# A change to a kernel

A Trainium2 kernel in raw Bass. Each change is traced through the code before it is run; then its result is given, and at the end why.

## The inputs

From the reference program:

~~~python
kernel_name = 'mk_adj_resnorm_d1_adj_r2_6e13eb'
_drawn_inputs = setup_inputs
def setup_inputs(seed: int=0):
    np.random.seed(seed)
    _w = jnp.asarray
    def _rec_inputs():
        import jax
        import jax.numpy as jnp
        _gk = jax.random.key(seed)
        x = -0.0002928 + 1 * jax.random.normal(jax.random.fold_in(_gk, 1), (4096, 256), jnp.float32)
        _a = jax.random.bernoulli(jax.random.fold_in(_gk, 2), 0.000976562, (4096, 4096))
        _a = jnp.logical_or(_a, jnp.swapaxes(_a, -1, -2))
        _a = jnp.logical_or(_a, jnp.eye(4096, dtype=bool))
        adj = _a.astype(jnp.int32)
        return (x, adj)
    x, adj = _rec_inputs()
    def _L0_gnn_setup():
        import jax, jax.numpy as jnp
        import numpy as np
        N = 4096
        IN_F = 256
        OUT_F = 256
        ALPHA = 0.2
        NEG_INF = -9000000000000000.0
        key = jax.random.key(seed)
        k1, k2, k3, k4, k5 = jax.random.split(key, 5)
        x = jax.random.normal(k1, (N, IN_F), dtype=jnp.float32)
        adj = jax.random.randint(k2, (N, N), 0, 2, dtype=jnp.int32)
        W = jax.random.normal(k3, (OUT_F, IN_F), dtype=jnp.float32) / np.sqrt(IN_F)
        a1 = jax.random.normal(k4, (OUT_F,), dtype=jnp.float32) / np.sqrt(2 * OUT_F)
        a2 = jax.random.normal(k5, (OUT_F,), dtype=jnp.float32) / np.sqrt(2 * OUT_F)
        return {'x': x, 'adj': adj, 'W': W, 'a1': a1, 'a2': a2}
    _L0_gnn_all = _L0_gnn_setup()
    _L0_gnn_in = {k: v for k, v in _L0_gnn_all.items() if k in ('W', 'a1', 'a2')}
    del _L0_gnn_all
    return {'x': x, 'adj': adj, 'L0_gnn_W': _L0_gnn_in['W'], 'L0_gnn_a1': _L0_gnn_in['a1'], 'L0_gnn_a2': _L0_gnn_in['a2']}
def setup_inputs(seed=0):
    import zlib
    import numpy as np
    out = dict(_drawn_inputs(seed))
    spreads = {}
    factors = {}
    for name, (base, spread) in spreads.items():
        noise = np.random.default_rng([zlib.crc32(name.encode()), seed]).standard_normal(out[name].shape)
        drawn = base * np.exp(spread * noise) if base else spread * noise
        out[name] = jnp.asarray(drawn.astype(out[name].dtype))
    for name, factor in factors.items():
        out[name] = (out[name] * factor).astype(out[name].dtype)
    return out
~~~

## The kernel

This version passes the check below.

~~~python
import concourse.bass as bass
from concourse import mybir
from contextlib import ExitStack
fp32 = mybir.dt.float32
fp16 = mybir.dt.float16
bf16 = mybir.dt.bfloat16
i32 = mybir.dt.int32
ALU = mybir.AluOpType
ACT = mybir.ActivationFunctionType
AX = mybir.AxisListType
P = 128
ALPHA = 0.2
R = 4.0
BIG = 2.0 ** 62
SHIFT = 10.0
EPS = 1e-5
HTOP = 2.0 ** 14
BANK = 512
PERIOD = 6
def gat_layer(nc, x, adj, W, a1, a2, out):
    N, F = x.shape
    NT = N // P
    KB = F // P
    NH = 2
    HC = N // NH
    NC = 4
    CC = N // NC
    CB = CC // P
    RC = 3
    HG = CC // F
    NG = NT // HG
    NS = NC - 1
    LOOPS = (NT - 3) // PERIOD
    PEELED = range(LOOPS * PERIOD + 1, NT)
    adj_v = adj.rearrange("(t p) (h c) -> t p h c", p=P, h=NH)
    x_v = x.rearrange("(t p) f -> p t f", p=P)
    out_v = out.rearrange("(t p) f -> t p f", p=P)
    ctx = ExitStack()
    with ctx:
        def sb(name, shape, dt):
            return ctx.enter_context(nc.sbuf_tensor(name, shape, dt))
        def sem(name):
            return ctx.enter_context(nc.semaphore(name))
        x_sb = sb("x_sb", [P, NT, F], fp32)
        h_hi = sb("h_hi", [P, NT, F], fp16)
        h_lo = sb("h_lo", [P, NT, F], fp16)
        h_full = sb("h_full", [P, CB, F], fp32)
        d_row = sb("d_row", [P, N], fp32)
        s_col = sb("s_col", [P, NT], fp32)
        ident = sb("ident", [P, P], fp32)
        ones = sb("ones", [P, P], fp32)
        half = sb("half", [P, 1], fp32)
        w_sb = sb("w_sb", [P, KB, F], fp32)
        wT = sb("wT", [P, KB, F], fp32)
        a12 = sb("a12", [P, KB, 2], fp32)
        w12 = sb("w12", [P, KB, 2], fp32)
        d_col = sb("d_col", [P, NT], fp32)
        xT = sb("xT", [P, KB, N], fp32)
        mags = sb("mags", [P, NG + 1], fp32)
        mag2 = sb("mag2", [P, 2], fp32)
        top2 = sb("top2", [P, 2], fp32)
        bound = sb("bound", [P, 1], fp32)
        pow2 = sb("pow2", [P, 1], fp32)
        rpow2 = sb("rpow2", [P, 1], fp32)
        sigma = sb("sigma", [P, 1], fp32)
        adj_sb = sb("adj_sb", [P, 2 * NH, HC], i32)
        w = sb("w", [P, 2, N], fp32)
        half_ring = RC * CC // 2
        e_full = xT[:, 0, 0:CC]
        e_hi = xT[:, 0, CC:CC + half_ring].bitcast(fp16).rearrange("p (r c) -> p r c", r=RC)
        e_lo = xT[:, 1, 0:half_ring].bitcast(fp16).rearrange("p (r c) -> p r c", r=RC)
        wmax = sb("wmax", [P, 2, NH], fp32)
        negmax = sb("negmax", [P, 2], fp32)
        den = sb("den", [P, 3, NH], fp32)
        dsum = sb("dsum", [P, 2], fp32)
        rden = sb("rden", [P, 2], fp32)
        y = sb("y", [P, 2, F], fp32)
        stats = sb("stats", [P, 2, 6], fp32)
        mv = sb("mv", [P, 2, 2], fp32)
        veps = sb("veps", [P, 2], fp32)
        rstd = sb("rstd", [P, 2], fp32)
        o_sb = sb("o_sb", [P, 2, F], fp32)
        diag = w[:, 1, :].rearrange("p (t q) -> p t q", t=NT)
        tp = [ctx.enter_context(nc.psum_tensor(f"tp{r}", [P, CC], fp32)) for r in range(RC)]
        acc = [ctx.enter_context(nc.psum_tensor(f"acc{r}", [P, BANK], fp32)) for r in range(2)]
        w_in = sem("w_in")
        a_in = sem("a_in")
        x_in = [sem(f"x_in{g}") for g in range(NG)]
        consts = sem("consts")
        const_step = sem("const_step")
        wT_ready = sem("wT_ready")
        wT_copied = sem("wT_copied")
        w12_ready = sem("w12_ready")
        w12_copied = sem("w12_copied")
        xT_ready = sem("xT_ready")
        xT_even = sem("xT_even")
        xT_odd = sem("xT_odd")
        sd_ready = sem("sd_ready")
        sd_copied = sem("sd_copied")
        diag_done = sem("diag_done")
        drow_ready = sem("drow_ready")
        drow_copied = sem("drow_copied")
        mag_step = sem("mag_step")
        mag_ready = sem("mag_ready")
        top_ready = sem("top_ready")
        sigma_ready = sem("sigma_ready")
        h_ready = sem("h_ready")
        hhi_done = sem("hhi_done")
        hlo_done = sem("hlo_done")
        adj_in = [sem(f"adj_in{r}") for r in range(2 * NH)]
        u_done = sem("u_done")
        relu_done = sem("relu_done")
        v_done = sem("v_done")
        negmax_done = sem("negmax_done")
        exp_done = sem("exp_done")
        tp_done = sem("tp_done")
        hi_done = sem("hi_done")
        lo_done = sem("lo_done")
        prod_done = sem("prod_done")
        dve_step = sem("dve_step")
        y_done = sem("y_done")
        mv_done = sem("mv_done")
        veps_done = sem("veps_done")
        rstd_done = sem("rstd_done")
        norm_done = sem("norm_done")
        stored = [sem(f"stored{r}") for r in range(2)]
        block = ctx.enter_context(nc.Block())
        @block.sync
        def _(sp):
            sp.dma_start(w_sb[:], W.rearrange("(b p) k -> p b k", p=P)).then_inc(w_in, 16)
            with nc.allow_non_contiguous_dma(reason="2 x 256 numbers"):
                sp.dma_start(a12[:, :, 0], a1.rearrange("(b p) -> p b", p=P)).then_inc(a_in, 16)
                sp.dma_start(a12[:, :, 1], a2.rearrange("(b p) -> p b", p=P)).then_inc(a_in, 16)
            for g in range(NG):
                ts = slice(g * HG, (g + 1) * HG)
                sp.dma_start(x_sb[:, ts, :], x_v[:, ts, :]).then_inc(x_in[g], 16)
            def load(i, c, ring_used=True):
                for h in range(NH):
                    if ring_used:
                        sp.wait_ge(v_done, NH * PERIOD * i + NH * (c - 2) + h + 1)
                    r = NH * (c % 2) + h
                    sp.dma_start(adj_sb[:, r, :], adj_v[PERIOD * i + c, :, h, :]).then_inc(adj_in[r], 16)
            def store(i, c):
                sp.wait_ge(norm_done, PERIOD * i + c + 1)
                sp.dma_start(out_v[PERIOD * i + c, :, :], o_sb[:, c % 2, :]).then_inc(stored[c % 2], 16)
            load(0, 0, False)
            load(0, 1, False)
            load(0, 2)
            load(0, 3)
            with sp.Fori(0, LOOPS) as i:
                for c in range(1, PERIOD + 1):
                    load(i, c + 3)
                    store(i, c - 1)
            for t in PEELED:
                if t + 3 < NT:
                    load(0, t + 3)
                store(0, t - 1)
            store(0, NT - 1)
            for r in range(2):
                sp.wait_ge(stored[r], 16 * (NT // 2))
        @block.gpsimd
        def _(pool):
            nc.gpsimd.memset(ident[:], 0.0).then_inc(const_step, 1)
            pool.wait_ge(const_step, 1)
            nc.gpsimd.affine_select(out=ident[:], in_=ident[:], compare_op=ALU.not_equal, fill=1.0, base=0,
                                    pattern=[[-1, P]], channel_multiplier=1).then_inc(consts, 1)
            nc.gpsimd.memset(ones[:], 1.0).then_inc(consts, 1)
            nc.gpsimd.memset(half[:], -0.5).then_inc(consts, 1)
            pool.wait_ge(mag_ready, 1)
            nc.gpsimd.partition_all_reduce(top2[:], mag2[:], P, bass.bass_isa.ReduceOp.max).then_inc(top_ready, 1)
            def normalise(i, c, ring_used=True):
                r = c % 2
                pool.wait_ge(mv_done, PERIOD * i + c + 1)
                nc.gpsimd.nop(nofuse=True)
                nc.gpsimd.tensor_scalar(veps[:, r:r + 1], mv[:, r, 1:2], 1.0, EPS,
                                        ALU.mult, ALU.add).then_inc(veps_done, 1)
                pool.wait_ge(veps_done, PERIOD * i + c + 1)
                nc.gpsimd.tensor_tensor(rstd[:, r:r + 1], veps[:, r:r + 1], half[:],
                                        ALU.pow).then_inc(rstd_done, 1)
                pool.wait_ge(rstd_done, PERIOD * i + c + 1)
                if ring_used:
                    pool.wait_ge(stored[r], 16 * (PERIOD // 2) * i + 16 * (c // 2))
                nc.gpsimd.nop(nofuse=True)
                nc.gpsimd.tensor_scalar(o_sb[:, r, :], y[:, r, :], mv[:, r, 0:1], rstd[:, r:r + 1],
                                        ALU.subtract, ALU.mult).then_inc(norm_done, 1)
            for t in range(2):
                normalise(0, t, False)
            with pool.Fori(0, LOOPS) as i:
                for c in range(2, PERIOD + 2):
                    normalise(i, c)
            for t in range(LOOPS * PERIOD + 2, NT):
                normalise(0, t)
        @block.scalar
        def _(act):
            for g in range(1, NG, 2):
                act.wait_ge(xT_ready, g + 1)
                nc.scalar.copy(xT[:, :, g * HG * P:(g + 1) * HG * P],
                               tp[g % RC][:].rearrange("p (b n) -> p b n", b=KB)).then_inc(xT_odd, 1)
            for c in range(NC):
                act.wait_ge(drow_ready, c + 1)
                nc.scalar.activation(d_row[:, c * CC:(c + 1) * CC], tp[(NG + c) % RC][:], ACT.Copy,
                                     scale=(1 - ALPHA) / BIG).then_inc(drow_copied, 1)
            def relu(i, c, h, ring_used=True):
                if ring_used:
                    act.wait_ge(tp_done, NC * PERIOD * i + NC * (c - 2) + 2 * h + 2)
                    nc.scalar.nop(nofuse=True)
                nc.scalar.activation(w[:, c % 2, h * HC:(h + 1) * HC], d_row[:, h * HC:(h + 1) * HC], ACT.Relu,
                                     bias=s_col[:, bass.ds(PERIOD * i + c, 1)], scale=R).then_inc(relu_done, 1)
            def expo(i, c, h, ring_used=True):
                if h == 0:
                    act.wait_ge(negmax_done, PERIOD * i + c + 1)
                    if ring_used:
                        act.wait_ge(y_done, PERIOD * i + c - 2)
                v = w[:, c % 2, h * HC:(h + 1) * HC]
                nc.scalar.activation(v, v, ACT.Exp, bias=negmax[:, c % 2:c % 2 + 1], scale=BIG / R,
                                     accum_out=den[:, c % 3, h:h + 1]).then_inc(exp_done, 1)
            def high(i, c, k, ring_used=True):
                act.wait_ge(tp_done, NC * PERIOD * i + NC * c + k + 1)
                r = (NC * c + k) % RC
                if k == NC - 1:
                    if ring_used:
                        act.wait_ge(prod_done, NC * PERIOD * i + NC * c)
                    nc.scalar.copy(e_full, tp[r][:]).then_inc(hi_done, 1)
                else:
                    if ring_used:
                        act.wait_ge(prod_done, NC * PERIOD * i + NC * c + k - RC + 1)
                    nc.scalar.copy(e_hi[:, r, :], tp[r][:]).then_inc(hi_done, 1)
            act.wait_ge(drow_copied, NC)
            act.wait_ge(sd_copied, 2)
            relu(0, 0, 0, False)
            relu(0, 0, 1, False)
            relu(0, 1, 0, False)
            relu(0, 1, 1, False)
            act.wait_ge(sigma_ready, 1)
            for g in range(NG):
                act.wait_ge(h_ready, g + 1)
                nc.scalar.activation(h_hi[:, g * HG:(g + 1) * HG, :],
                                     tp[(NG + NC + g) % RC][:].rearrange("p (t f) -> p t f", t=HG),
                                     ACT.Copy, scale=sigma[:, 0:1]).then_inc(hhi_done, 1)
                if g == 2:
                    expo(0, 0, 0, False)
                if g == 4:
                    expo(0, 0, 1, False)
            def tile(i, c):
                t = c if type(i) is int else None
                high(i, c, 0, t != 0)
                if t is None or t + 2 < NT:
                    relu(i, c + 2, 0)
                high(i, c, 1, t != 0)
                if t is None or t + 1 < NT:
                    expo(i, c + 1, 0, t is None or t >= 2)
                high(i, c, 2, t != 0)
                if t is None or t + 1 < NT:
                    expo(i, c + 1, 1)
                high(i, c, 3, t != 0)
                if t is None or t + 2 < NT:
                    relu(i, c + 2, 1)
            tile(0, 0)
            tile(0, 1)
            for t in range(2, PERIOD + 1):
                tile(0, t)
            with act.Fori(1, LOOPS) as i:
                for c in range(1, PERIOD + 1):
                    tile(i, c)
            for t in PEELED:
                tile(0, t)
        @block.vector
        def _(dve):
            dve.wait_ge(wT_ready, 1)
            nc.vector.tensor_copy(wT[:], tp[0][:, 0:KB * F].rearrange("p (b f) -> p b f", b=KB)
                                  ).then_inc(wT_copied, 1)
            dve.wait_ge(w12_ready, 1)
            nc.vector.tensor_copy(w12[:], acc[0][:, 0:2 * KB].rearrange("p (b f) -> p b f", b=KB)
                                  ).then_inc(w12_copied, 1)
            for g in range(NG):
                dve.wait_ge(x_in[g], 16)
                nc.vector.tensor_reduce(mags[:, g:g + 1], x_sb[:, g * HG:(g + 1) * HG, :], AX.XY, ALU.max,
                                        apply_absolute_value=True).then_inc(mag_step, 1)
                if g % 2 == 0:
                    dve.wait_ge(xT_ready, g + 1)
                    nc.vector.tensor_copy(xT[:, :, g * HG * P:(g + 1) * HG * P],
                                          tp[g % RC][:].rearrange("p (b n) -> p b n", b=KB)
                                          ).then_inc(xT_even, 1)
            dve.wait_ge(sd_ready, 1)
            sd = acc[1][:, 0:2 * NT].rearrange("p (t k) -> p t k", k=2)
            nc.vector.tensor_copy(d_col[:], sd[:, :, 1]).then_inc(sd_copied, 1)
            nc.vector.tensor_scalar(s_col[:], sd[:, :, 0], R * (1 - ALPHA) / BIG, None, ALU.mult
                                    ).then_inc(sd_copied, 1)
            dve.wait_ge(sd_copied, 1)
            dve.wait_ge(consts, 3)
            nc.vector.tensor_tensor(diag, ident[:].unsqueeze(1).broadcast_to([P, NT, P]),
                                    d_col[:].unsqueeze(2).broadcast_to([P, NT, P]), ALU.mult
                                    ).then_inc(diag_done, 1)
            nc.vector.tensor_reduce(mag2[:, 1:2], w_sb[:], AX.XY, ALU.max,
                                    apply_absolute_value=True).then_inc(mag_step, 1)
            dve.wait_ge(mag_step, NG + 1)
            nc.vector.tensor_reduce(mag2[:, 0:1], mags[:, 0:NG], AX.X, ALU.max).then_inc(mag_ready, 1)
            dve.wait_ge(top_ready, 1)
            nc.vector.tensor_scalar(bound[:], top2[:, 0:1], top2[:, 1:2], float(F), ALU.mult, ALU.mult
                                    ).then_inc(mag_step, 1)
            dve.wait_ge(mag_step, NG + 2)
            nc.vector.tensor_scalar(rpow2[:], bound[:], 1e-30, None, ALU.max).then_inc(mag_step, 1)
            dve.wait_ge(mag_step, NG + 3)
            nc.vector.tensor_scalar(pow2[:].bitcast(i32), rpow2[:].bitcast(i32), 0x7F800000, None,
                                    ALU.bitwise_and).then_inc(mag_step, 1)
            dve.wait_ge(mag_step, NG + 4)
            nc.vector.reciprocal(rpow2[:], pow2[:]).then_inc(mag_step, 1)
            dve.wait_ge(mag_step, NG + 5)
            nc.vector.tensor_scalar(sigma[:], rpow2[:], HTOP, None, ALU.mult).then_inc(sigma_ready, 1)
            def edges(i, c, h):
                r = NH * (c % 2) + h
                dve.wait_ge(adj_in[r], 16 * (PERIOD // 2) * i + 16 * (c // 2 + 1))
                nc.vector.scalar_tensor_tensor(
                    out=adj_sb[:, r, :].bitcast(fp32), in0=adj_sb[:, r, :], scalar=0.0,
                    in1=d_row[:, h * HC:(h + 1) * HC], op0=ALU.is_equal, op1=ALU.subtract).then_inc(u_done, 1)
            def scores(i, c, h):
                r = NH * (c % 2) + h
                dve.wait_ge(u_done, NH * PERIOD * i + NH * c + h + 1)
                dve.wait_ge(relu_done, NH * PERIOD * i + NH * c + h + 1)
                if h:
                    dve.wait_ge(v_done, NH * PERIOD * i + NH * c + h)
                nc.vector.nop(nofuse=True)
                v = w[:, c % 2, h * HC:(h + 1) * HC]
                nc.vector.tensor_tensor_reduce(
                    out=v, in0=v, in1=adj_sb[:, r, :].bitcast(fp32), scale=1.0,
                    scalar=(wmax[:, c % 2, h - 1:h] if h else -3e38), op0=ALU.subtract, op1=ALU.max,
                    accum_out=wmax[:, c % 2, h:h + 1]).then_inc(v_done, 1)
            def row_max(i, c, ring_used=True):
                dve.wait_ge(v_done, NH * PERIOD * i + NH * (c + 1))
                if ring_used:
                    dve.wait_ge(exp_done, NH * PERIOD * i + NH * (c - 1))
                nc.vector.tensor_scalar(negmax[:, c % 2:c % 2 + 1], wmax[:, c % 2, NH - 1:NH], -BIG / R, SHIFT,
                                        ALU.mult, ALU.add).then_inc(negmax_done, 1)
            def low(i, c, k):
                dve.wait_ge(hi_done, NC * PERIOD * i + NC * c + k + 1)
                r = (NC * c + k) % RC
                nc.vector.tensor_tensor(e_lo[:, r, :], tp[r][:], e_hi[:, r, :], ALU.subtract
                                        ).then_inc(lo_done, 1)
            def residual(i, c, ring_used=True):
                r = c % 2
                step = 3 * PERIOD * i + 3 * c
                dve.wait_ge(prod_done, NC * PERIOD * i + NC * (c + 1))
                nc.vector.tensor_scalar(dsum[:, r:r + 1], den[:, c % 3, 0:1], den[:, c % 3, 1:2], sigma[:, 0:1],
                                        ALU.add, ALU.mult).then_inc(dve_step, 1)
                dve.wait_ge(dve_step, step + 1)
                nc.vector.reciprocal(rden[:, r:r + 1], dsum[:, r:r + 1]).then_inc(dve_step, 1)
                dve.wait_ge(dve_step, step + 2)
                if ring_used:
                    dve.wait_ge(norm_done, PERIOD * i + c - 1)
                nc.vector.scalar_tensor_tensor(
                    out=y[:, r, :], in0=acc[r][:, 0:F], scalar=rden[:, r:r + 1],
                    in1=x_sb[:, bass.ds(PERIOD * i + c, 1), :].rearrange("p t f -> p (t f)"),
                    op0=ALU.mult, op1=ALU.add).then_inc(y_done, 1)
                dve.wait_ge(y_done, PERIOD * i + c + 1)
                nc.vector.bn_stats(stats[:, r, :], y[:, r, :]).then_inc(dve_step, 1)
                dve.wait_ge(dve_step, step + 3)
                nc.vector.nop(nofuse=True)
                nc.vector.bn_aggr(mv[:, r, :], stats[:, r, :]).then_inc(mv_done, 1)
            dve.wait_ge(drow_copied, NC)
            edges(0, 0, 0)
            edges(0, 0, 1)
            scores(0, 0, 0)
            scores(0, 0, 1)
            row_max(0, 0, False)
            edges(0, 1, 0)
            scores(0, 1, 0)
            edges(0, 1, 1)
            for g in range(NG):
                dve.wait_ge(hhi_done, g + 1)
                hp = tp[(NG + NC + g) % RC][:].rearrange("p (t f) -> p t f", t=HG)
                if (g + 1) * HG > NS * CB:
                    b0 = g * HG - NS * CB
                    nc.vector.tensor_scalar(h_full[:, b0:b0 + HG, :], hp, sigma[:, 0:1], None, ALU.mult)
                nc.vector.scalar_tensor_tensor(
                    out=h_lo[:, g * HG:(g + 1) * HG, :], in0=hp, scalar=sigma[:, 0:1],
                    in1=h_hi[:, g * HG:(g + 1) * HG, :], op0=ALU.mult, op1=ALU.subtract).then_inc(hlo_done, 1)
            def tile(i, c):
                t = c if type(i) is int else None
                low(i, c, 0)
                if t is None or t + 1 < NT:
                    scores(i, c + 1, 1)
                    row_max(i, c + 1, t is None or t >= 1)
                low(i, c, 1)
                if t is None or t + 2 < NT:
                    edges(i, c + 2, 0)
                    scores(i, c + 2, 0)
                low(i, c, 2)
                if t != 0:
                    residual(i, c - 1, t is None or t >= 3)
                if t is None or t + 2 < NT:
                    edges(i, c + 2, 1)
            for t in range(PERIOD + 1):
                tile(0, t)
            with dve.Fori(1, LOOPS) as i:
                for c in range(1, PERIOD + 1):
                    tile(i, c)
            for t in PEELED:
                tile(0, t)
            residual(0, NT - 1)
        @block.tensor
        def _(pe):
            pe.wait_ge(consts, 3)
            pe.wait_ge(w_in, 16)
            pe.wait_ge(a_in, 32)
            for b in range(KB):
                for fb in range(KB):
                    last = nc.tensor.transpose(tp[0][:, b * F + fb * P:b * F + (fb + 1) * P],
                                               w_sb[:, fb, b * P:(b + 1) * P], ident[:])
            last.then_inc(wT_ready, 1)
            for b in range(KB):
                for fb in range(KB):
                    last = nc.tensor.matmul(acc[0][:, 2 * b:2 * b + 2], w_sb[:, fb, b * P:(b + 1) * P],
                                            a12[:, fb, :], start=(fb == 0), stop=(fb == KB - 1))
            last.then_inc(w12_ready, 1)
            pe.wait_ge(wT_copied, 1)
            for g in range(NG):
                pe.wait_ge(x_in[g], 16)
                if g >= RC:
                    before = g - RC
                    pe.wait_ge(xT_odd if before % 2 else xT_even, before // 2 + 1)
                for b in range(KB):
                    for u in range(HG):
                        last = nc.tensor.transpose(tp[g % RC][:, (b * HG + u) * P:(b * HG + u + 1) * P],
                                                   x_sb[:, g * HG + u, b * P:(b + 1) * P], ident[:])
                last.then_inc(xT_ready, 1)
            pe.wait_ge(w12_copied, 1)
            pe.wait_ge(xT_even, NG // 2)
            pe.wait_ge(xT_odd, NG // 2)
            for t in range(NT):
                for b in range(KB):
                    last = nc.tensor.matmul(acc[1][:, 2 * t:2 * t + 2], xT[:, b, t * P:(t + 1) * P],
                                            w12[:, b, :], start=(b == 0), stop=(b == KB - 1))
            last.then_inc(sd_ready, 1)
            pe.wait_ge(diag_done, 1)
            for c in range(NC):
                if c >= RC:
                    pe.wait_ge(drow_copied, c - RC + 1)
                for q in range(CC // BANK):
                    lo = c * CC + q * BANK
                    last = nc.tensor.matmul(tp[(NG + c) % RC][:, q * BANK:(q + 1) * BANK], ones[:],
                                            w[:, 1, lo:lo + BANK], start=True, stop=True)
                last.then_inc(drow_ready, 1)
            pe.wait_ge(drow_copied, NC)
            for g in range(NG):
                if g >= RC:
                    pe.wait_ge(hlo_done, g - RC + 1)
                for u in range(HG):
                    t = g * HG + u
                    for b in range(KB):
                        last = nc.tensor.matmul(tp[(NG + NC + g) % RC][:, u * F:(u + 1) * F],
                                                xT[:, b, t * P:(t + 1) * P], wT[:, b, :],
                                                start=(b == 0), stop=(b == KB - 1))
                last.then_inc(h_ready, 1)
            def flip(i, c, k, ring_used=True):
                if k % 2 == 0:
                    pe.wait_ge(exp_done, NH * PERIOD * i + NH * c + k // 2 + 1)
                if ring_used:
                    if (k - RC) % NC == NC - 1:
                        pe.wait_ge(hi_done, NC * PERIOD * i + NC * c + k - RC + 1)
                    else:
                        tiles, kk = (k - RC) // NC, (k - RC) % NC
                        pe.wait_ge(lo_done, NS * PERIOD * i + NS * (c + tiles) + kk + 1)
                r = (NC * c + k) % RC
                for b in range(CB):
                    j = k * CB + b
                    last = nc.tensor.transpose(tp[r][:, b * P:(b + 1) * P], w[:, c % 2, j * P:(j + 1) * P], ident[:])
                last.then_inc(tp_done, 1)
            def product(i, c, k, ring_used=True):
                r = (NC * c + k) % RC
                sums = acc[c % 2][:, 0:F]
                if k == 0 and ring_used:
                    pe.wait_ge(y_done, PERIOD * i + c - 1)
                if k < NS:
                    pe.wait_ge(lo_done, NS * PERIOD * i + NS * c + k + 1)
                    for b in range(CB):
                        j = k * CB + b
                        hi = e_hi[:, r, b * P:(b + 1) * P]
                        nc.tensor.matmul(sums, hi, h_hi[:, j, :], start=(j == 0), stop=False)
                        nc.tensor.matmul(sums, hi, h_lo[:, j, :], start=False, stop=False)
                        last = nc.tensor.matmul(sums, e_lo[:, r, b * P:(b + 1) * P], h_hi[:, j, :],
                                                start=False, stop=False)
                else:
                    pe.wait_ge(hi_done, NC * PERIOD * i + NC * c + k + 1)
                    for b in range(CB):
                        last = nc.tensor.matmul(sums, e_full[:, b * P:(b + 1) * P], h_full[:, b, :],
                                                start=False, stop=(b == CB - 1))
                last.then_inc(prod_done, 1)
            def tile(i, c):
                t = c if type(i) is int else None
                for k in range(NC):
                    if k + 2 < NC:
                        flip(i, c, k + 2, t != 0 or k + 2 >= RC)
                    elif t is None or t + 1 < NT:
                        flip(i, c + 1, k + 2 - NC)
                    product(i, c, k, t is None or t >= 2)
            pe.wait_ge(hlo_done, NG)
            flip(0, 0, 0, False)
            flip(0, 0, 1, False)
            for t in range(PERIOD + 1):
                tile(0, t)
            with pe.Fori(1, LOOPS) as i:
                for c in range(1, PERIOD + 1):
                    tile(i, c)
            for t in PEELED:
                tile(0, t)
_INS = ['x', 'adj', 'L0_gnn_W', 'L0_gnn_a1', 'L0_gnn_a2']
def kernel(**inputs):
    import numpy as _np
    import concourse.bacc as _bacc
    from concourse import mybir as _mybir
    from concourse.bass_utils import run_bass_kernel_spmd as _run
    nc = _bacc.Bacc("TRN2", target_bir_lowering=False, num_devices=1)
    arrays, args = {}, []
    for name in _INS:
        a = _np.ascontiguousarray(inputs[name])
        arrays[f"in_{name}_dram"] = a
        args.append(nc.dram_tensor(f"in_{name}_dram", a.shape, _mybir.dt.from_np(a.dtype), kind="ExternalInput").ap())
    shape = inputs['x'].shape
    out = nc.dram_tensor("out_0_dram", shape, _mybir.dt.float32, kind="ExternalOutput").ap()
    gat_layer(nc, *args, out)
    r = _run(nc, [arrays], core_ids=[0])
    return r.results[0]["out_0_dram"]
~~~

## The check

Each version is built for the chip and then run in the instruction-level simulator with its race detector on. The run must end, and the outputs must be finite and agree with the reference within bounds. A version can fail by a data race, a semaphore race, a deadlock, NaN or inf, wrong values, a read of memory that it has not written, or a refusal by the build. The simulator fills memory that was never written with NaN and refuses most reads of bytes that still belong to an earlier tile.

## Change 1, to the kernel above

~~~diff
--- before.py
+++ after.py
@@ -29,7 +29,7 @@
     RC = 3
     HG = CC // F
     NG = NT // HG
-    NS = NC - 1
+    GC = HG * P
     LOOPS = (NT - 3) // PERIOD
     PEELED = range(LOOPS * PERIOD + 1, NT)
     adj_v = adj.rearrange("(t p) (h c) -> t p h c", p=P, h=NH)
@@ -44,7 +44,6 @@
         x_sb = sb("x_sb", [P, NT, F], fp32)
         h_hi = sb("h_hi", [P, NT, F], fp16)
         h_lo = sb("h_lo", [P, NT, F], fp16)
-        h_full = sb("h_full", [P, CB, F], fp32)
         d_row = sb("d_row", [P, N], fp32)
         s_col = sb("s_col", [P, NT], fp32)
         ident = sb("ident", [P, P], fp32)
@@ -66,8 +65,7 @@
         adj_sb = sb("adj_sb", [P, 2 * NH, HC], i32)
         w = sb("w", [P, 2, N], fp32)
         half_ring = RC * CC // 2
-        e_full = xT[:, 0, 0:CC]
-        e_hi = xT[:, 0, CC:CC + half_ring].bitcast(fp16).rearrange("p (r c) -> p r c", r=RC)
+        e_hi = xT[:, 0, 0:half_ring].bitcast(fp16).rearrange("p (r c) -> p r c", r=RC)
         e_lo = xT[:, 1, 0:half_ring].bitcast(fp16).rearrange("p (r c) -> p r c", r=RC)
         wmax = sb("wmax", [P, 2, NH], fp32)
         negmax = sb("negmax", [P, 2], fp32)
@@ -96,7 +94,8 @@
         xT_even = sem("xT_even")
         xT_odd = sem("xT_odd")
         sd_ready = sem("sd_ready")
-        sd_copied = sem("sd_copied")
+        s_copied = sem("s_copied")
+        d_copied = sem("d_copied")
         diag_done = sem("diag_done")
         drow_ready = sem("drow_ready")
         drow_copied = sem("drow_copied")
@@ -117,7 +116,10 @@
         hi_done = sem("hi_done")
         lo_done = sem("lo_done")
         prod_done = sem("prod_done")
-        dve_step = sem("dve_step")
+        dsum_done = sem("dsum_done")
+        rden_done = sem("rden_done")
+        scaled_done = sem("scaled_done")
+        stats_done = sem("stats_done")
         y_done = sem("y_done")
         mv_done = sem("mv_done")
         veps_done = sem("veps_done")
@@ -168,6 +170,13 @@
             nc.gpsimd.memset(half[:], -0.5).then_inc(consts, 1)
             pool.wait_ge(mag_ready, 1)
             nc.gpsimd.partition_all_reduce(top2[:], mag2[:], P, bass.bass_isa.ReduceOp.max).then_inc(top_ready, 1)
+            def add_x(i, c):
+                r = c % 2
+                pool.wait_ge(scaled_done, PERIOD * i + c + 1)
+                nc.gpsimd.nop(nofuse=True)
+                nc.gpsimd.tensor_tensor(y[:, r, :], y[:, r, :],
+                                        x_sb[:, bass.ds(PERIOD * i + c, 1), :].rearrange("p t f -> p (t f)"),
+                                        ALU.add).then_inc(y_done, 1)
             def normalise(i, c, ring_used=True):
                 r = c % 2
                 pool.wait_ge(mv_done, PERIOD * i + c + 1)
@@ -184,22 +193,30 @@
                 nc.gpsimd.tensor_scalar(o_sb[:, r, :], y[:, r, :], mv[:, r, 0:1], rstd[:, r:r + 1],
                                         ALU.subtract, ALU.mult).then_inc(norm_done, 1)
             for t in range(2):
+                add_x(0, t)
                 normalise(0, t, False)
             with pool.Fori(0, LOOPS) as i:
                 for c in range(2, PERIOD + 2):
+                    add_x(i, c)
                     normalise(i, c)
             for t in range(LOOPS * PERIOD + 2, NT):
+                add_x(0, t)
                 normalise(0, t)
         @block.scalar
         def _(act):
-            for g in range(1, NG, 2):
-                act.wait_ge(xT_ready, g + 1)
-                nc.scalar.copy(xT[:, :, g * HG * P:(g + 1) * HG * P],
-                               tp[g % RC][:].rearrange("p (b n) -> p b n", b=KB)).then_inc(xT_odd, 1)
-            for c in range(NC):
-                act.wait_ge(drow_ready, c + 1)
-                nc.scalar.activation(d_row[:, c * CC:(c + 1) * CC], tp[(NG + c) % RC][:], ACT.Copy,
+            def d_group(g):
+                act.wait_ge(drow_ready, g + 1)
+                nc.scalar.activation(d_row[:, g * GC:(g + 1) * GC], acc[g % 2][:, 0:GC], ACT.Copy,
                                      scale=(1 - ALPHA) / BIG).then_inc(drow_copied, 1)
+            for g in range(NG):
+                if g % 2:
+                    act.wait_ge(xT_ready, g + 1)
+                    nc.scalar.copy(xT[:, :, g * GC:(g + 1) * GC],
+                                   tp[g % 2][:].rearrange("p (b n) -> p b n", b=KB)).then_inc(xT_odd, 1)
+                if g >= 2:
+                    d_group(g - 2)
+            d_group(NG - 2)
+            d_group(NG - 1)
             def relu(i, c, h, ring_used=True):
                 if ring_used:
                     act.wait_ge(tp_done, NC * PERIOD * i + NC * (c - 2) + 2 * h + 2)
@@ -210,23 +227,26 @@
                 if h == 0:
                     act.wait_ge(negmax_done, PERIOD * i + c + 1)
                     if ring_used:
-                        act.wait_ge(y_done, PERIOD * i + c - 2)
+                        act.wait_ge(dsum_done, PERIOD * i + c - 2)
                 v = w[:, c % 2, h * HC:(h + 1) * HC]
                 nc.scalar.activation(v, v, ACT.Exp, bias=negmax[:, c % 2:c % 2 + 1], scale=BIG / R,
                                      accum_out=den[:, c % 3, h:h + 1]).then_inc(exp_done, 1)
             def high(i, c, k, ring_used=True):
                 act.wait_ge(tp_done, NC * PERIOD * i + NC * c + k + 1)
+                if ring_used:
+                    act.wait_ge(prod_done, NC * PERIOD * i + NC * c + k - RC + 1)
                 r = (NC * c + k) % RC
-                if k == NC - 1:
-                    if ring_used:
-                        act.wait_ge(prod_done, NC * PERIOD * i + NC * c)
-                    nc.scalar.copy(e_full, tp[r][:]).then_inc(hi_done, 1)
-                else:
-                    if ring_used:
-                        act.wait_ge(prod_done, NC * PERIOD * i + NC * c + k - RC + 1)
-                    nc.scalar.copy(e_hi[:, r, :], tp[r][:]).then_inc(hi_done, 1)
-            act.wait_ge(drow_copied, NC)
-            act.wait_ge(sd_copied, 2)
+                nc.scalar.copy(e_hi[:, r, :], tp[r][:]).then_inc(hi_done, 1)
+            def scaled(i, c, ring_used=True):
+                r = c % 2
+                act.wait_ge(prod_done, NC * PERIOD * i + NC * (c + 1))
+                act.wait_ge(rden_done, PERIOD * i + c + 1)
+                if ring_used:
+                    act.wait_ge(norm_done, PERIOD * i + c - 1)
+                nc.scalar.activation(y[:, r, :], acc[r][:, 0:F], ACT.Copy, scale=rden[:, r:r + 1]
+                                     ).then_inc(scaled_done, 1)
+            act.wait_ge(drow_copied, NG)
+            act.wait_ge(s_copied, NG)
             relu(0, 0, 0, False)
             relu(0, 0, 1, False)
             relu(0, 1, 0, False)
@@ -235,7 +255,7 @@
             for g in range(NG):
                 act.wait_ge(h_ready, g + 1)
                 nc.scalar.activation(h_hi[:, g * HG:(g + 1) * HG, :],
-                                     tp[(NG + NC + g) % RC][:].rearrange("p (t f) -> p t f", t=HG),
+                                     tp[g % RC][:].rearrange("p (t f) -> p t f", t=HG),
                                      ACT.Copy, scale=sigma[:, 0:1]).then_inc(hhi_done, 1)
                 if g == 2:
                     expo(0, 0, 0, False)
@@ -249,12 +269,16 @@
                 high(i, c, 1, t != 0)
                 if t is None or t + 1 < NT:
                     expo(i, c + 1, 0, t is None or t >= 2)
+                if t != 0:
+                    scaled(i, c - 1, t is None or t >= 3)
                 high(i, c, 2, t != 0)
                 if t is None or t + 1 < NT:
                     expo(i, c + 1, 1)
-                high(i, c, 3, t != 0)
+                high(i, c, 3)
                 if t is None or t + 2 < NT:
                     relu(i, c + 2, 1)
+                if t == NT - 1:
+                    scaled(i, c)
             tile(0, 0)
             tile(0, 1)
             for t in range(2, PERIOD + 1):
@@ -272,25 +296,31 @@
             dve.wait_ge(w12_ready, 1)
             nc.vector.tensor_copy(w12[:], acc[0][:, 0:2 * KB].rearrange("p (b f) -> p b f", b=KB)
                                   ).then_inc(w12_copied, 1)
-            for g in range(NG):
+            def sd_group(g):
+                ts = slice(g * HG, (g + 1) * HG)
+                dve.wait_ge(sd_ready, g + 1)
+                sd = tp[RC - 1][:, BANK * (g % 2):BANK * (g % 2) + 2 * HG].rearrange("p (t k) -> p t k", k=2)
+                nc.vector.tensor_copy(d_col[:, ts], sd[:, :, 1]).then_inc(d_copied, 1)
+                nc.vector.tensor_scalar(s_col[:, ts], sd[:, :, 0], R * (1 - ALPHA) / BIG, None, ALU.mult
+                                        ).then_inc(s_copied, 1)
+                dve.wait_ge(d_copied, g + 1)
+                if g == 0:
+                    dve.wait_ge(consts, 3)
+                nc.vector.tensor_tensor(diag[:, ts, :], ident[:].unsqueeze(1).broadcast_to([P, HG, P]),
+                                        d_col[:, ts].unsqueeze(2).broadcast_to([P, HG, P]), ALU.mult
+                                        ).then_inc(diag_done, 1)
+            for g in range(NG):
+                if g % 2 == 0:
+                    dve.wait_ge(xT_ready, g + 1)
+                    nc.vector.tensor_copy(xT[:, :, g * GC:(g + 1) * GC],
+                                          tp[g % 2][:].rearrange("p (b n) -> p b n", b=KB)
+                                          ).then_inc(xT_even, 1)
                 dve.wait_ge(x_in[g], 16)
                 nc.vector.tensor_reduce(mags[:, g:g + 1], x_sb[:, g * HG:(g + 1) * HG, :], AX.XY, ALU.max,
                                         apply_absolute_value=True).then_inc(mag_step, 1)
-                if g % 2 == 0:
-                    dve.wait_ge(xT_ready, g + 1)
-                    nc.vector.tensor_copy(xT[:, :, g * HG * P:(g + 1) * HG * P],
-                                          tp[g % RC][:].rearrange("p (b n) -> p b n", b=KB)
-                                          ).then_inc(xT_even, 1)
-            dve.wait_ge(sd_ready, 1)
-            sd = acc[1][:, 0:2 * NT].rearrange("p (t k) -> p t k", k=2)
-            nc.vector.tensor_copy(d_col[:], sd[:, :, 1]).then_inc(sd_copied, 1)
-            nc.vector.tensor_scalar(s_col[:], sd[:, :, 0], R * (1 - ALPHA) / BIG, None, ALU.mult
-                                    ).then_inc(sd_copied, 1)
-            dve.wait_ge(sd_copied, 1)
-            dve.wait_ge(consts, 3)
-            nc.vector.tensor_tensor(diag, ident[:].unsqueeze(1).broadcast_to([P, NT, P]),
-                                    d_col[:].unsqueeze(2).broadcast_to([P, NT, P]), ALU.mult
-                                    ).then_inc(diag_done, 1)
+                if g >= 1:
+                    sd_group(g - 1)
+            sd_group(NG - 1)
             nc.vector.tensor_reduce(mag2[:, 1:2], w_sb[:], AX.XY, ALU.max,
                                     apply_absolute_value=True).then_inc(mag_step, 1)
             dve.wait_ge(mag_step, NG + 1)
@@ -336,27 +366,23 @@
                 r = (NC * c + k) % RC
                 nc.vector.tensor_tensor(e_lo[:, r, :], tp[r][:], e_hi[:, r, :], ALU.subtract
                                         ).then_inc(lo_done, 1)
-            def residual(i, c, ring_used=True):
+            def inv_sum(i, c, ring_used=True):
                 r = c % 2
-                step = 3 * PERIOD * i + 3 * c
-                dve.wait_ge(prod_done, NC * PERIOD * i + NC * (c + 1))
+                dve.wait_ge(exp_done, NH * PERIOD * i + NH * (c + 1))
+                if ring_used:
+                    dve.wait_ge(scaled_done, PERIOD * i + c - 1)
                 nc.vector.tensor_scalar(dsum[:, r:r + 1], den[:, c % 3, 0:1], den[:, c % 3, 1:2], sigma[:, 0:1],
-                                        ALU.add, ALU.mult).then_inc(dve_step, 1)
-                dve.wait_ge(dve_step, step + 1)
-                nc.vector.reciprocal(rden[:, r:r + 1], dsum[:, r:r + 1]).then_inc(dve_step, 1)
-                dve.wait_ge(dve_step, step + 2)
-                if ring_used:
-                    dve.wait_ge(norm_done, PERIOD * i + c - 1)
-                nc.vector.scalar_tensor_tensor(
-                    out=y[:, r, :], in0=acc[r][:, 0:F], scalar=rden[:, r:r + 1],
-                    in1=x_sb[:, bass.ds(PERIOD * i + c, 1), :].rearrange("p t f -> p (t f)"),
-                    op0=ALU.mult, op1=ALU.add).then_inc(y_done, 1)
+                                        ALU.add, ALU.mult).then_inc(dsum_done, 1)
+                dve.wait_ge(dsum_done, PERIOD * i + c + 1)
+                nc.vector.reciprocal(rden[:, r:r + 1], dsum[:, r:r + 1]).then_inc(rden_done, 1)
+            def moments(i, c):
+                r = c % 2
                 dve.wait_ge(y_done, PERIOD * i + c + 1)
-                nc.vector.bn_stats(stats[:, r, :], y[:, r, :]).then_inc(dve_step, 1)
-                dve.wait_ge(dve_step, step + 3)
+                nc.vector.bn_stats(stats[:, r, :], y[:, r, :]).then_inc(stats_done, 1)
+                dve.wait_ge(stats_done, PERIOD * i + c + 1)
                 nc.vector.nop(nofuse=True)
                 nc.vector.bn_aggr(mv[:, r, :], stats[:, r, :]).then_inc(mv_done, 1)
-            dve.wait_ge(drow_copied, NC)
+            dve.wait_ge(drow_copied, NG)
             edges(0, 0, 0)
             edges(0, 0, 1)
             scores(0, 0, 0)
@@ -367,10 +393,7 @@
             edges(0, 1, 1)
             for g in range(NG):
                 dve.wait_ge(hhi_done, g + 1)
-                hp = tp[(NG + NC + g) % RC][:].rearrange("p (t f) -> p t f", t=HG)
-                if (g + 1) * HG > NS * CB:
-                    b0 = g * HG - NS * CB
-                    nc.vector.tensor_scalar(h_full[:, b0:b0 + HG, :], hp, sigma[:, 0:1], None, ALU.mult)
+                hp = tp[g % RC][:].rearrange("p (t f) -> p t f", t=HG)
                 nc.vector.scalar_tensor_tensor(
                     out=h_lo[:, g * HG:(g + 1) * HG, :], in0=hp, scalar=sigma[:, 0:1],
                     in1=h_hi[:, g * HG:(g + 1) * HG, :], op0=ALU.mult, op1=ALU.subtract).then_inc(hlo_done, 1)
@@ -386,9 +409,12 @@
                     scores(i, c + 2, 0)
                 low(i, c, 2)
                 if t != 0:
-                    residual(i, c - 1, t is None or t >= 3)
+                    inv_sum(i, c - 1, t is None or t >= 3)
                 if t is None or t + 2 < NT:
                     edges(i, c + 2, 1)
+                low(i, c, 3)
+                if t is None or t >= 2:
+                    moments(i, c - 2)
             for t in range(PERIOD + 1):
                 tile(0, t)
             with dve.Fori(1, LOOPS) as i:
@@ -396,7 +422,9 @@
                     tile(i, c)
             for t in PEELED:
                 tile(0, t)
-            residual(0, NT - 1)
+            inv_sum(0, NT - 1)
+            moments(0, NT - 2)
+            moments(0, NT - 1)
         @block.tensor
         def _(pe):
             pe.wait_ge(consts, 3)
@@ -413,53 +441,64 @@
                                             a12[:, fb, :], start=(fb == 0), stop=(fb == KB - 1))
             last.then_inc(w12_ready, 1)
             pe.wait_ge(wT_copied, 1)
-            for g in range(NG):
+            def x_group(g):
                 pe.wait_ge(x_in[g], 16)
-                if g >= RC:
-                    before = g - RC
-                    pe.wait_ge(xT_odd if before % 2 else xT_even, before // 2 + 1)
+                if g >= 2:
+                    pe.wait_ge(xT_odd if g % 2 else xT_even, g // 2)
                 for b in range(KB):
                     for u in range(HG):
-                        last = nc.tensor.transpose(tp[g % RC][:, (b * HG + u) * P:(b * HG + u + 1) * P],
+                        last = nc.tensor.transpose(tp[g % 2][:, (b * HG + u) * P:(b * HG + u + 1) * P],
                                                    x_sb[:, g * HG + u, b * P:(b + 1) * P], ident[:])
                 last.then_inc(xT_ready, 1)
-            pe.wait_ge(w12_copied, 1)
-            pe.wait_ge(xT_even, NG // 2)
-            pe.wait_ge(xT_odd, NG // 2)
-            for t in range(NT):
-                for b in range(KB):
-                    last = nc.tensor.matmul(acc[1][:, 2 * t:2 * t + 2], xT[:, b, t * P:(t + 1) * P],
-                                            w12[:, b, :], start=(b == 0), stop=(b == KB - 1))
-            last.then_inc(sd_ready, 1)
-            pe.wait_ge(diag_done, 1)
-            for c in range(NC):
-                if c >= RC:
-                    pe.wait_ge(drow_copied, c - RC + 1)
-                for q in range(CC // BANK):
-                    lo = c * CC + q * BANK
-                    last = nc.tensor.matmul(tp[(NG + c) % RC][:, q * BANK:(q + 1) * BANK], ones[:],
-                                            w[:, 1, lo:lo + BANK], start=True, stop=True)
-                last.then_inc(drow_ready, 1)
-            pe.wait_ge(drow_copied, NC)
-            for g in range(NG):
+            def sd_group(g):
+                pe.wait_ge(xT_odd if g % 2 else xT_even, g // 2 + 1)
+                if g >= 2:
+                    pe.wait_ge(s_copied, g - 1)
+                for u in range(HG):
+                    t = g * HG + u
+                    for b in range(KB):
+                        last = nc.tensor.matmul(tp[RC - 1][:, BANK * (g % 2) + 2 * u:BANK * (g % 2) + 2 * u + 2],
+                                                xT[:, b, t * P:(t + 1) * P], w12[:, b, :],
+                                                start=(b == 0), stop=(b == KB - 1))
+                last.then_inc(sd_ready, 1)
+            def d_group(g):
+                pe.wait_ge(diag_done, g + 1)
+                if g >= 2:
+                    pe.wait_ge(drow_copied, g - 1)
+                nc.tensor.matmul(acc[g % 2][:, 0:GC], ones[:], w[:, 1, g * GC:(g + 1) * GC],
+                                 start=True, stop=True).then_inc(drow_ready, 1)
+            def h_group(g):
+                if g == 0:
+                    pe.wait_ge(xT_even, NG // 2)
+                    pe.wait_ge(xT_odd, NG // 2)
+                if g == RC - 1:
+                    pe.wait_ge(s_copied, NG)
                 if g >= RC:
                     pe.wait_ge(hlo_done, g - RC + 1)
                 for u in range(HG):
                     t = g * HG + u
                     for b in range(KB):
-                        last = nc.tensor.matmul(tp[(NG + NC + g) % RC][:, u * F:(u + 1) * F],
+                        last = nc.tensor.matmul(tp[g % RC][:, u * F:(u + 1) * F],
                                                 xT[:, b, t * P:(t + 1) * P], wT[:, b, :],
                                                 start=(b == 0), stop=(b == KB - 1))
                 last.then_inc(h_ready, 1)
+            pe.wait_ge(w12_copied, 1)
+            for g in range(NG):
+                x_group(g)
+                if g >= 1:
+                    sd_group(g - 1)
+                if g >= 2:
+                    d_group(g - 2)
+            sd_group(NG - 1)
+            d_group(NG - 2)
+            d_group(NG - 1)
+            for g in range(NG):
+                h_group(g)
             def flip(i, c, k, ring_used=True):
                 if k % 2 == 0:
                     pe.wait_ge(exp_done, NH * PERIOD * i + NH * c + k // 2 + 1)
                 if ring_used:
-                    if (k - RC) % NC == NC - 1:
-                        pe.wait_ge(hi_done, NC * PERIOD * i + NC * c + k - RC + 1)
-                    else:
-                        tiles, kk = (k - RC) // NC, (k - RC) % NC
-                        pe.wait_ge(lo_done, NS * PERIOD * i + NS * (c + tiles) + kk + 1)
+                    pe.wait_ge(lo_done, NC * PERIOD * i + NC * c + k - RC + 1)
                 r = (NC * c + k) % RC
                 for b in range(CB):
                     j = k * CB + b
@@ -469,21 +508,15 @@
                 r = (NC * c + k) % RC
                 sums = acc[c % 2][:, 0:F]
                 if k == 0 and ring_used:
-                    pe.wait_ge(y_done, PERIOD * i + c - 1)
-                if k < NS:
-                    pe.wait_ge(lo_done, NS * PERIOD * i + NS * c + k + 1)
-                    for b in range(CB):
-                        j = k * CB + b
-                        hi = e_hi[:, r, b * P:(b + 1) * P]
-                        nc.tensor.matmul(sums, hi, h_hi[:, j, :], start=(j == 0), stop=False)
-                        nc.tensor.matmul(sums, hi, h_lo[:, j, :], start=False, stop=False)
-                        last = nc.tensor.matmul(sums, e_lo[:, r, b * P:(b + 1) * P], h_hi[:, j, :],
-                                                start=False, stop=False)
-                else:
-                    pe.wait_ge(hi_done, NC * PERIOD * i + NC * c + k + 1)
-                    for b in range(CB):
-                        last = nc.tensor.matmul(sums, e_full[:, b * P:(b + 1) * P], h_full[:, b, :],
-                                                start=False, stop=(b == CB - 1))
+                    pe.wait_ge(scaled_done, PERIOD * i + c - 1)
+                pe.wait_ge(lo_done, NC * PERIOD * i + NC * c + k + 1)
+                for b in range(CB):
+                    j = k * CB + b
+                    hi = e_hi[:, r, b * P:(b + 1) * P]
+                    nc.tensor.matmul(sums, hi, h_hi[:, j, :], start=(j == 0), stop=False)
+                    nc.tensor.matmul(sums, hi, h_lo[:, j, :], start=False, stop=False)
+                    last = nc.tensor.matmul(sums, e_lo[:, r, b * P:(b + 1) * P], h_hi[:, j, :],
+                                            start=False, stop=(j == NT - 1))
                 last.then_inc(prod_done, 1)
             def tile(i, c):
                 t = c if type(i) is int else None
~~~

### Trace

1. The diff, in order. Numbers used: NT=32, NC=4, CC=1024, CB=8, RC=3, HG=4, NG=8, PERIOD=6, LOOPS=4.
 - `NS` goes; `GC = HG * P` = 512 appears.
 - `h_full` and `e_full` go; `e_hi` starts at `xT[:, 0, 0:1536]`.
 - `sd_copied` splits into `s_copied` and `d_copied`; `dve_step` becomes `dsum_done`, `rden_done`, `scaled_done`, `stats_done`.
 - Pool gains `add_x`, which writes `y` and increments `y_done`.
 - Act: the prologue copies are interleaved per group; `d_group` reads `acc[g % 2]`; `high` is uniform over k; `scaled` is new and sits between `expo(i, c + 1, 0)` and `high(i, c, 2)`.
 - DVE: `sd_group` per group on banks of `tp[2]`; `residual` splits into `inv_sum` and `moments`; `low(i, c, 3)` is new.
 - PE: `x_group`, `sd_group`, `d_group`, `h_group`; `flip` and `product` wait on `lo_done` counted by 4; `product` waits on `scaled_done`.

2. Space and names. `h_full` took 8·256·4 = 8192 bytes per partition; no SBUF tensor is added. PSUM is still 3·2 + 2 = 8 banks. `e_hi` and `e_lo` each cover 1536 fp32 of their own xT half, so they do not overlap. Every new semaphore name is declared. The use of SBUF shrinks.

3. Prologue transposes. Does `x_group(g)` overwrite `tp[g % 2]` before it is copied? At g=2 it waits `xT_even >= 1`, the copy of group 0; at g=3, `xT_odd >= 1`, group 1; at g=7, `xT_odd >= 3`, group 5. For g=0 the wT copy out of `tp[0]` is covered by `pe.wait_ge(wT_copied, 1)`. Each reuse waits for the copy of two groups before.

4. Score columns in `tp[2]`. `sd_group(g)` writes bank g%2. At g=2 it waits `s_copied >= 1`, the `s_col` read of group 0. Is the `d_col` read of group 0 also finished? PE ran `d_group(0)` in loop trip 2, before `sd_group(2)` in trip 3; it waits `diag_done >= 1`, and DVE issues that product only after `dve.wait_ge(d_copied, g + 1)`. The chain through `diag_done` orders both reads. The group being read and the group being written use different banks, so no collision there.

5. `d_group` on `acc`. `acc[0]` held w12 sums; `pe.wait_ge(w12_copied, 1)` precedes the loop. At g=2, `drow_copied >= 1` covers Act's read of group 0. `diag` lives in `w[:, 1, :]`; Act's `relu(0, 1, ...)` overwrites it after `drow_copied >= 8`, by which time all eight products have read it.

6. Does the prologue stall? PE runs x0, x1, sd0 (xT_even 1, DVE trip 0), x2, sd1 (xT_odd 1, Act trip 1), d0 (diag_done 1, DVE trip 1, which needs sd_ready 1), x3, sd2 (xT_even 2, DVE trip 2), d1 (diag_done 2, DVE trip 2). Act trip 2 waits drow_ready 1, given by d0; trip 3 needs x3. A later trip: x5 waits xT_odd 2, Act trip 3, whose predecessor is `d_group(0)`. At the end DVE's `sd_group(7)` needs sd_ready 8, given by `sd_group(7)` on PE. Each wait points to work already issued or not blocked by it.

7. `h_group`. Groups 0 and 1 reuse `tp[0]`, `tp[1]` after `xT_even >= 4` and `xT_odd >= 4`; group 2 waits `s_copied >= 8`; from g=3, `hlo_done >= g-2`. DVE reads `tp[g % RC]` after `hhi_done`, so Act's read is ordered too. PE waits `hlo_done >= 8` before the flips, and xT's last reads finish before `e_hi` is written, since `high` waits on `tp_done` of a later PE instruction.

8. Ring counts. With n = 4c+k, `flip` waits `lo_done >= n-2`, so low n-3 has read that slot; `high` waits `prod_done >= n-2`. In tile 0, k=0..2 skip the waits, while `flip(0,0,3)` waits lo_done 1 and `high(0, 0, 3)` waits prod_done 1. The uniform count of four lows per tile agrees with `low(i, c, 3)`.

9. Tile 0 trip. Act: high0, relu(2,0), high1, expo(1,0), no `scaled` since t=0, high2, expo(1,1), high3, relu(2,1). DVE: low0, scores(1,1), row_max(1), low1, edges and scores for tile 2, low2, no `inv_sum` since `if t != 0`, edges, low3, no `moments`. So after tile 0, `rden_done` is 0 and `hi_done` reaches 4.

10. Tile 1 trip on Act: `high(0,1,0)` makes hi_done 5, relu(3,0), `high(0,1,1)` makes it 6, `expo(0, 2, 0)` without its ring wait, then `scaled(0, 0, False)`. That waits `prod_done >= 4`, which products of tile 0 give, and `act.wait_ge(rden_done, PERIOD * i + c + 1)` = 1. Who makes rden_done 1?

11. Only `inv_sum` increments it. `inv_sum(0, 0)` is called in DVE's tile 1, after `low(i, c, 2)`. That low runs `dve.wait_ge(hi_done, NC * PERIOD * i + NC * c + k + 1)` = 4+2+1 = 7. The seventh `hi_done` increment comes from `high(0, 1, 2)`, which Act issues after `scaled(0, 0)`. So Act waits on DVE for rden 1, and DVE waits on Act for hi 7. Could either queue step past its wait? The Trainium skill's PSUM page says the ScalarE and VectorE queues are strict FIFO, and each wait stands in that engine's own stream ahead of the work the other needs. The other increments of `hi_done` all come from `high`; six have been issued. The cycle is closed.

12. Does any other path break it? `exp_done >= 2` in `inv_sum(0, 0)` would be met, but DVE never reaches it. The final `inv_sum(0, NT - 1)` comes much later. The placement inside the Fori bodies is the same, so the steady state has the same cycle, though it is never reached.

13. Remaining places. `add_x` on Pool uses only SBUF operands, so the ban on PSUM for GpSimd is kept, and `scaled` reads PSUM on Act, which may. `inv_sum` waits `scaled_done` before reusing `rden` two tiles later. `moments` waits on `y_done`, now from Pool. Pool itself sits at `scaled_done >= 1` and feeds nothing in the cycle.

14. Weighing: the prologue and tile 0 close without a race, and no operand looks refusable. The cycle between `scaled(0, 0)` before `high(0, 1, 2)` on Act and `inv_sum(0, 0)` after `low(0, 1, 2)` on DVE depends on no timing, so the forecast is a deadlock in tile 1 before any output row is stored.

Verdict before the run: it deadlocks (chance of passing: 2 in 100).

### Result

The version deadlocked.

~~~text
DeadlockException: Deadlock detected!
simulate(): machine quiescent with 47 timeline(s) still parked — deadlock:
  core 0 I-1336: parked on SemWait { wait: SyncWait { sync_type: semaphore, id: 142, ant_name: Some("hi_done"), wait_mode: sem_ge_imm, wait_value: Some(7), wait_reg: None }, receive_overhead_ns: 7 }
  core 0 I-2562: parked on SemWait { wait: SyncWait { sync_type: semaphore, id: 143, ant_name: Some("lo_done"), wait_mode: sem_ge_imm, wait_value: Some(7), wait_reg: None }, receive_overhead_ns: 29 }
[cut]
~~~

## Trying a fix

Step 11 found this cycle: `hi_done` 7 in the message is the wait of `low(0, 1, 2)`, ahead of `inv_sum(0, 0)`, and `lo_done` 7 fits `product(0, 1, 2)`. Issuing `high(i, c, 2)` before `scaled` cures every printed tile.

~~~diff
--- before.py
+++ after.py
@@ -270,7 +270,7 @@
                 if t is None or t + 1 < NT:
                     expo(i, c + 1, 0, t is None or t >= 2)
+                high(i, c, 2, t != 0)
                 if t != 0:
                     scaled(i, c - 1, t is None or t >= 3)
-                high(i, c, 2, t != 0)
                 if t is None or t + 1 < NT:
                     expo(i, c + 1, 1)
~~~

`high(0, 1, 2)` needs only `tp_done` 7 and `prod_done` 4, neither of which waits for `scaled(0, 0)`. Then `low(0, 1, 2)` and `inv_sum(0, 0)` can run and supply `rden_done` 1. No count or space changes. `product(i, c, 0)` still needs only the `scaled` of tile c-2, from the Act tile before. The main risk is a fault in the untested ring of `y`, Pool's `add_x` or the loop bodies; their waits count out correctly. Chance of passing: 88 in 100.

The patched version passed the check.

The run bears out the cause: with `high(i, c, 2)` issued before `scaled`, every tile finishes, the loop bodies and the `y` ring included. It was not run on a chip. The patch cures the fault and keeps the change. It gives up starting `scaled` ahead of `high(i, c, 2)` on Act. Moving `inv_sum` to just before `low(i, c, 2)` on DVE would also open the cycle, by the counts.

## Why change 1 failed

The rule comes from the code: each engine's stream is in order, so two waits that each need an increment from behind the other can never be met. In the passing kernel `residual` stood at the same place in DVE's tile, but Act's only wait on it before `high(i, c, 2)`, in `expo(i, c + 1, 0)`, was for `y_done` c-1, which the call in the tile before gives. The hang page of the Trainium skill lists unsatisfiable waits as a cause of hangs, so a chip would hang too.

The trace in hindsight. Step 11 decided it. The printed part of the message shows the wait of DVE for `hi_done` 7; the wait of Act for `rden_done` 1 is not in the printed lines, and the patched run, in which only the place of `high(i, c, 2)` before `scaled` differs, bears that side out. Step 8's ring counts also agree with the second parked wait: PE passes `flip(0, 2, 0)`, which needs `lo_done` 6, and stops at `product(0, 1, 2)`, which needs 4 + 2 + 1 = 7. The first run reaching tile 1 agrees with step 6, that the prologue does not stall. The patched version keeps the lines of steps 3 to 7 and passed with the race detector on. Step 12's claim that the steady state has the same cycle was not run. No step rested on left-out lines.

To carry over. When one engine's work is split so that another engine finishes it, place both halves in each engine's issue order and check that the producer's increment does not sit behind a wait that only the consumer's later instruction meets; run the first tile where the new wait is active with real counts.
